# Quantised cross-attention product, normalisation and feed-forward with routed low-rank experts

A Trainium2 kernel in raw Bass, and a series of changes to it. Each change is traced through the code, then its result is given.

The kernel is written with one explicit program per engine and hand-placed semaphores. A first loop of `STEPS` = 32 steps brings x in through three `xt` slots, adds the attention result, splits each tile into two FP16 halves (`hi_of` on ACT, `lo_of` on DVE), and for the second batch stores the tile to `x_kept` from ACT's DMA queue, counted in `x_stored[n % 3]`. The feed-forward part then scales and splits each weight block (`w_sums`, `w_high`, `w_low`, `w_bound_of`, `w_scale_of`), multiplies on PE, and combines base and low-rank results in `lora_of` and `out_of`; the second batch uses seven products per pair of blocks. The three `xt` slots are reused by address: `hwT[1]` lies over slot 0, `u[2]` and `u[3]` over slot 1, and `sq` over slot 2. Semaphore waits are what keep the old readers of those bytes ahead of the new writers.

## The inputs

The reference program's inputs, by name, type and shape:

~~~text
x: float32 [2, 1024, 2048]
ctx_4096: float32 [2, 2048, 2048]
L0_xattn_x1_scale: float32 [1]
L0_xattn_x1_zp: float32 [1]
L0_xattn_x2_scale: float32 [1]
L0_xattn_x2_zp: float32 [1]
L0_ffn_W_base: float32 [2048, 2048]
L0_ffn_b_base: float32 [2048]
L0_ffn_W_router: float32 [8, 2048]
L0_ffn_lora_A: float32 [8, 16, 2048]
L0_ffn_lora_B: float32 [8, 2048, 16]
~~~

## The kernel

This version passes the check below. Parts that the changes do not touch are left out, as marked.

~~~python
import concourse.bass as bass
from concourse import mybir
from contextlib import ExitStack
FP32 = mybir.dt.float32
FP16 = mybir.dt.float16
I32 = mybir.dt.int32
U8 = mybir.dt.uint8
ALU = mybir.AluOpType
ACT = mybir.ActivationFunctionType
AX = mybir.AxisListType
P = 128
BATCH = 2
TOKENS = 1024
D = 2048
KT = D // P
JT = D // P
CH = 512
NC = TOKENS // CH
W3 = 342
NCH = 3
QW = NCH * W3
WIDTH = [W3, W3, TOKENS - 2 * W3]
NEED = [3, 6, 8]
RING = 4
NQ = 3
TT = TOKENS // P
E, R = 8, 16
AR = E * R + E
AR1 = AR + 1
EPS = 1e-5
ROUND = 1.5 * 2.0 ** 23
SQRT_D = 46.0
SCALING = 2.0
HALF = KT // 2
PAIRS = KT // 2
STEPS = BATCH * JT
GROUPS = [[0, 1, 2]] + [[n] for n in range(3, JT)] + [[JT, JT + 1]] + [[n] for n in range(JT + 2, STEPS)]
ORDER = [(0, 0), (1, 0), (0, 1), (2, 0), (1, 1), (2, 1), (0, 2), (1, 2), (2, 2)]
ORDER += [(n, c) for g in GROUPS[1:] for c in range(NCH) for n in g]
POS = {nc_: i for i, nc_ in enumerate(ORDER)}
ROWS = BATCH * TT
EXPONENT = 0x7F800000
UNITS = JT // 2
PRODUCTS = 7
HOLES = 4
W_SLOTS = 10
PLAIN = NC * JT
DIFF_AT = [2, 3, 5, 6, 8, 9, 11, 12]
FIRST_MADE = {13: (0, 1), 14: (2, 3, 4), 15: (5, 6)}
MADE = [(0, 0, 1), (1, 1, 1), (4, 2, 4), (2, 2, 4), (3, 0, 4), (5, 1, 1), (6, 3, 4)]
SUMS = (2, 3, 4, 5)
MADE_AT = {p: k for k, (p, _, _) in enumerate(MADE)}
QUARTERS = [(0, 0), (1, 1), (0, 1), (1, 0)]
TAKES = 7
QUARTER_AT = [0, 3, 5, 6]
FREED = [0, 1, 2, 3, 5, 6, 7]
def xattn_ffn(nc, x, xT, ctx, s1, z1, s2, z2, w_t, w_n, bias, ar, b_t, outT):
    es = ExitStack()
    with es:
        base = (nc.sbuf_base + 31) // 32 * 32
        at = {"top": base}
        def take(name, nbytes):
            at[name] = at["top"]
            at["top"] += (nbytes + 31) // 32 * 32
            return at[name]
        def place(name, shape, dtype, offset):
            return nc.alloc_sbuf_tensor_at(name, shape, dtype, offset=offset)
        def small(name, shape, dtype=FP32):
            n = 1
            for d in shape[1:]:
                n *= d
            return place(name, shape, dtype, take(name, n * (2 if dtype == FP16 else 4)))
        XB = [take(f"xb{b}", JT * 2 * TOKENS * 2) for b in range(BATCH)]
        Q = take("q", KT * QW * 2)
        C = take("c", 2 * KT * P * 4)
        CR = take("cr", NQ * KT * P * 2)
        CU = take("cu", KT * P)
        ACC = take("acc", TOKENS * 4)
        XT = take("xt", 3 * TOKENS * 4)
        x2p = [place(f"x2p{b}", [P, JT, 2, TOKENS], FP16, XB[b]) for b in range(BATCH)]
        q1T = [place("q1T0", [P, KT, QW], FP16, XB[1]), place("q1T1", [P, KT, QW], FP16, Q)]
        ROW_AT = [XB[0], XB[1] + KT * QW * 2]
        ROW_SLOTS = [7, 2]
# ... lines 84 to 94 left out
        w_f = [place(f"w_f{s}", [P, HALF, P], FP32, Q + 4 * KT * P * 2 + s * HALF * P * 4) for s in range(2)]
        w_r = place("w_r", [P, D // 2], FP32, Q + 4 * KT * P * 2 + 2 * HALF * P * 4)
        gt = place("gt", [P, TT, E, E], FP32, C)
        eq = place("eq", [P, TT, E, E], FP32, C + CH * 4)
# ... lines 99 to 110 left out
        HW_AT = [CU, XT]
        hwT = [[place(f"hwT{b}_{h}", [P, TOKENS], FP16, HW_AT[b] + h * TOKENS * 2) for h in range(2)] for b in range(BATCH)]
        TAIL = CU + 2 * TOKENS * 2
        b_f = [place(f"b_f{s}", [P, P], FP32, TAIL + s * P * 4) for s in range(2)]
        b_p = [[place(f"b_p{s}_{h}", [P, P], FP16, TAIL + 2 * P * 4 + (2 * s + h) * P * 2) for h in range(2)] for s in range(2)]
        U_AT = [Q + 7 * CH * 8, Q + 7 * CH * 8 + CH * 4, XT + 2 * CH * 4, XT + 3 * CH * 4]
        u = [place(f"u{s}", [P, CH], FP32, U_AT[s]) for s in range(4)]
        sq = [place(f"sq{s}", [P, CH], FP32, XT + (4 + s) * CH * 4) for s in range(2)]
        SLOT_AT = [Q + n * CH * 8 for n in (4, 5, 6, 0, 1, 2)]
# ... lines 120 to 143 left out
        bias_s = small("bias_s", [P, JT])
        wst = small("wst", [P, 2, 2, 4])
        w_max = small("w_max", [P, 2])
        w_exp = small("w_exp", [P, 2, 2])
# ... lines 148 to 157 left out
        def pc(i):
            return par[:, i:i + 1]
# ... lines 160 to 167 left out
        pair = [es.enter_context(nc.psum_tensor(f"pair{i}", [P, 2 * CH], FP32)) for i in range(4)]
        bank = [pair[i // 2][:, (i % 2) * CH:(i % 2 + 1) * CH] for i in range(8)]
        scratch = nc.dram_tensor("scratch", [8, P], FP32, kind="Internal").ap()
        x_kept = nc.dram_tensor("x_kept", [JT, P, TOKENS], FP32, kind="Internal").ap()
        xd_kept = nc.dram_tensor("xd_kept", [JT, P, 2, TOKENS], FP16, kind="Internal").ap()
        nat_rows = nc.dram_tensor("nat_rows", [BATCH, 3, TOKENS], FP32, kind="Internal").ap()
        def sem(name):
            return es.enter_context(nc.semaphore(name))
# ... lines 176 to 197 left out
        xt_landed = [sem(f"xt_landed{s}") for s in range(3)]
        x_stored = [sem(f"x_stored{s}") for s in range(3)]
        y_ready = sem("y_ready")
        y_taken = sem("y_taken")
        hi_done = sem("hi_done")
        sq_done = sem("sq_done")
        lo_done = sem("lo_done")
        acc_done = sem("acc_done")
        stat_ready = sem("stat_ready")
        ln_shift = sem("ln_shift")
        ar_landed = sem("ar_landed")
        ar_max = sem("ar_max")
        ar_scaled = sem("ar_scaled")
        ar_hi = sem("ar_hi")
        ar_lo = sem("ar_lo")
        asum_ready = sem("asum_ready")
        h_ready = sem("h_ready")
        nat_step = sem("nat_step")
        nat_std = sem("nat_std")
        route_step = sem("route_step")
        route_exp = sem("route_exp")
        hw_ready = sem("hw_ready")
        hw_step = sem("hw_step")
        nat_prev = sem("nat_prev")
        b_step = sem("b_step")
        pool_step = sem("pool_step")
        nat_ready = sem("nat_ready")
        h_step = sem("h_step")
        h_bound = sem("h_bound")
        h_spread = sem("h_spread")
        h_turned = sem("h_turned")
        h_split = sem("h_split")
        g_step = sem("g_step")
        nat_turned = sem("nat_turned")
        nat_copied = sem("nat_copied")
        nat_out = sem("nat_out")
        spread_landed = [sem(f"spread_landed{b}") for b in range(BATCH + 1)]
        wr_landed = sem("wr_landed")
        wf_landed = [sem(f"wf_landed{s}") for s in range(2)]
        b_landed = [sem(f"b_landed{s}") for s in range(2)]
        w_copied = sem("w_copied")
        w_summed = sem("w_summed")
        w_step = sem("w_step")
        w_bound = sem("w_bound")
        w_out = sem("w_out")
        w_in = sem("w_in")
        w_scaled = sem("w_scaled")
        w_hi = sem("w_hi")
        w_lo = sem("w_lo")
        g_ready = sem("g_ready")
        g_taken = sem("g_taken")
        u_step = sem("u_step")
        u_ready = sem("u_ready")
        stored = [sem(f"stored{s}") for s in range(4)]
        xr_landed = [sem(f"xr_landed{s}") for s in range(4)]
        lsc_ready = sem("lsc_ready")
        lora_taken = sem("lora_taken")
        xd_landed = sem("xd_landed")
        xd_step = sem("xd_step")
        xd_ready = sem("xd_ready")
        xd_hi = sem("xd_hi")
        xd_lo = sem("xd_lo")
        xd_stored = sem("xd_stored")
        xd_back = [sem(f"xd_back{s}") for s in range(4)]
        wq_landed = [sem(f"wq_landed{s}") for s in range(4)]
        us_step = sem("us_step")
        us_ready = sem("us_ready")
        wq_sum = sem("wq_sum")
        s_hi = sem("s_hi")
        s_lo = sem("s_lo")
        b2_landed = [sem(f"b2_landed{s}") for s in range(2)]
        b2_step = sem("b2_step")
        lsc2_ready = sem("lsc2_ready")
        product = sem("product")
        p1_copied = sem("p1_copied")
        c_taken = sem("c_taken")
        MEAN, VE, STD, RS, RSX, MR, SH, NSM = range(8)
        H_BANKS = [[6, 0, 1], [2, 3, 4]]
        def h_tile(b, t):
            return bank[H_BANKS[b][t // 3]][:, (t % 3) * AR1:(t % 3 + 1) * AR1]
        def nat_bank(b):
            return bank[(7, 0)[b]]
        def h_turned_bank(b, c):
            return bank[(6, 0)[c] if b == 0 else (2, 3)[c]]
        def base_bank(m):
            return bank[(5, 7, 6, 0)[m % 4]]
        def bound_bank(i):
            return bank[(4, 6, 6)[i]][:, 0:P]
        def h_bound_bank(b):
            return bank[(1, 0)[b]][:, 3 * P:4 * P]
        def lora_bank(m):
            return bank[(1, 4)[m % 2]] if m < PLAIN else bank[(1, 4, 0)[(m - PLAIN) % 3]]
        PRODUCT_BANK = [2, 3, 5, 7, 6]
        def product_bank(i, p):
            return bank[PRODUCT_BANK[(PRODUCTS * i + p) % 5]]
        def w_of(i, p, part):
            s = (PRODUCTS * i + p) % W_SLOTS
            if s < HOLES:
                return x2p[1][:, 2 * s:2 * s + 2, part, CH:TOKENS]
            return w_slot[s - HOLES][:, part, :, :]
        first, second = slice(0, CH), slice(CH, TOKENS)
        X_OF = [(x2p[1], 0, first), (x2p[1], HALF, first), (x2p[0], 0, first), (x2p[0], HALF, second),
                (x2p[0], 0, second), (x2p[1], HALF, second), (x2p[0], HALF, first)]
        XD_AT = [2, 3, 4, 6]
        def x_of(p, k, part):
            t, k0, half = X_OF[p]
            return t[:, k0 + k, part, half]
# ... lines 305 to 312 left out
        OUTS = PLAIN + 4 * UNITS
        def kept(n):
            return len([m for m in range(JT, n + 1) if m % 3 == n % 3])
        block = es.enter_context(nc.Block())
        @block.sync
        def _(sp):
# ... lines 319 to 324 left out
            def load_ctx(n):
                if n >= 2:
                    sp.wait_ge(ctx_bytes, n - 1)
                sp.dma_start(ctx_f[n % 2][:, :], ctx[n // JT, n % JT, :, :, :].rearrange("p k n -> p (k n)")).then_inc(ctx_landed[n % 2], 16)
            def load_xt(n):
                if n >= 3:
                    sp.wait_ge(sq_done, n - 2)
                    sp.wait_ge(lo_done, n - 2)
                    if n - 3 >= JT:
                        sp.wait_ge(x_stored[n % 3], 16 * kept(n - 3))
                b, j = n // JT, n % JT
                sp.dma_start(xt[n % 3][:, :], xT[j * P:(j + 1) * P, b * TOKENS:(b + 1) * TOKENS]).then_inc(xt_landed[n % 3], 16)
# ... lines 337 to 357 left out
            sp.dma_start(ar_f[:, :, :], ar).then_inc(ar_landed, 16)
            for n in range(3, STEPS):
                load_xt(n)
                if n + 3 < STEPS:
                    load_ctx(n + 3)
                if n % 2 and (n + 1) // 2 < TT:
                    load_rows(TT + (n + 1) // 2)
            def load_wr(j, s):
                if 2 * j + s:
                    sp.wait_ge(w_summed, 2 * j + s)
                sp.dma_start(w_r[:, :], w_n[j * P:(j + 1) * P, s * (D // 2):(s + 1) * (D // 2)]).then_inc(wr_landed, 16)
            def load_wf(j):
                for s in range(2):
                    if j:
                        sp.wait_ge(w_lo, 2 * j - 1 + s)
                    sp.dma_start(w_f[s][:, :, :], w_t[j, :, s * HALF:(s + 1) * HALF, :]).then_inc(wf_landed[s], 16)
            def load_b(j):
                if j >= 2:
                    sp.wait_ge(b_step, 4 * j - 4)
                sp.dma_start(b_f[j % 2][:, :], b_t[:, j * P:(j + 1) * P]).then_inc(b_landed[j % 2], 16)
            def rows_out(b):
                sp.wait_ge(nat_copied, b + 1)
                sp.dma_start(nat_rows[b].rearrange("m (t p) -> (m t) p", p=P), natT[:, b, :]).then_inc(nat_out, 16)
# ... lines 381 to 387 left out
            def load_x(m):
                b, j, c = out_at(m)
                sp.wait_ge(stored[m % 4], 16 * (m // 4))
                sp.dma_start(u[m % 4][:, :], x_kept[j, :, c * CH:(c + 1) * CH]).then_inc(xr_landed[m % 4], 16)
            def store(m):
                b, j, c = out_at(m)
                sp.wait_ge(u_ready, m + 1)
                sp.dma_start(outT[j * P:(j + 1) * P, b * TOKENS + c * CH:b * TOKENS + (c + 1) * CH], u[m % 4][:, :]).then_inc(stored[m % 4], 16)
# ... lines 396 to 405 left out
            def store_xd(k):
                sp.wait_ge(xd_lo, 2 * k + 2)
                for s in range(2):
                    sp.dma_start(xd_kept[k + UNITS * s, :, :, :], xd_p[s][:, :, :]).then_inc(xd_stored, 16)
            def load_wq(i, s):
                if i == 0:
                    sp.wait_ge(xd_stored, 32 * UNITS)
                elif s == 0:
                    sp.wait_ge(s_lo, PRODUCTS * (i - 1) + 5)
                elif s == 1:
                    sp.wait_ge(s_lo, PRODUCTS * (i - 1) + 6)
                elif s == 2:
                    sp.wait_ge(wq_sum, 4 * i)
                else:
                    sp.wait_ge(s_lo, PRODUCTS * i)
                sp.dma_start(w_q[s][:, :, :].rearrange("p h c -> p (h c)"),
                             w_t[i + UNITS * (s // 2), :, (s % 2) * HALF:(s % 2 + 1) * HALF, :].rearrange("p k o -> p (k o)")
                             ).then_inc(wq_landed[s], 16)
            def load_b2(i):
                if i:
                    sp.wait_ge(b2_step, 4 * i)
                else:
                    sp.wait_ge(b_step, 4 * JT)
                for s in range(2):
                    j = i + UNITS * s
                    sp.dma_start(b_f[s][:, :], b_t[:, j * P:(j + 1) * P]).then_inc(b2_landed[s], 16)
            sp.wait_ge(y_ready, len(ORDER))
            load_wr(0, 0)
            load_wf(0)
            load_wr(0, 1)
            sp.wait_ge(stat_ready, BATCH)
            load_b(0)
            load_b(1)
            load_wr(1, 0)
            load_wf(1)
            load_wr(1, 1)
            for n in range(STEPS - 3, STEPS):
                sp.wait_ge(x_stored[n % 3], 16 * kept(n))
            sp.wait_ge(lo_done, STEPS)
            sp.wait_ge(acc_done, STEPS)
            rows_out(0)
            rows_in(0, 0)
            rows_out(1)
            load_b(2)
            load_wr(2, 0)
            load_wf(2)
            load_wr(2, 1)
            load_wr(3, 0)
            load_wr(3, 1)
            store(0)
            for j in range(1, JT):
                if j + 2 < JT:
                    load_b(j + 2)
                    load_wf(j + 2)
                if j + 3 < JT:
                    load_wr(j + 3, 0)
                if j in DIFF_AT:
                    load_xd(DIFF_AT.index(j))
                if j == JT - 3:
                    for s in range(4):
                        load_wq(0, s)
                if j + 3 < JT:
                    load_wr(j + 3, 1)
                store(2 * j - 1)
                if j == JT - 1:
                    rows_in(1, 0)
                    load_x(PLAIN)
                    load_x(PLAIN + 1)
                    load_b2(0)
                if j in DIFF_AT:
                    store_xd(DIFF_AT.index(j))
                store(2 * j)
            for s in (0, 2, 1, 3):
                load_wq(1, s)
# ... lines 480 to 506 left out
        def _(act):
            A = nc.scalar
# ... lines 509 to 512 left out
            def ln_std_of(T):
                act.wait_ge(ln_var, T + 1)
                A.activation(std1[:, T:T + 1], lnt[:, T % 2, 0:1], ACT.Sqrt).then_inc(ln_std, 1)
# ... lines 516 to 529 left out
            def ctx_bytes_of(n):
                act.wait_ge(ctx_landed[n % 2], 16 * (n // 2 + 1))
                if n >= 1:
                    act.wait_ge(ctx_ready, n)
                A.activation(ctx_u[:, :], ctx_f[n % 2][:, :], ACT.Identity, bias=Z2, scale=IS2).then_inc(ctx_bytes, 1)
            def col_add_of(n):
                act.wait_ge(col_ready, n + 1)
                act.wait_ge(y_taken, POS[n, NCH - 1] + 1)
                A.activation(xt[n % 3][:, :], xt[n % 3][:, :], ACT.Identity, bias=colt[:, n % 2:n % 2 + 1]).then_inc(col_added, 1)
            def hi_of(n):
                b, j = n // JT, n % JT
                act.wait_ge(col_added, n + 1)
                if j == 0:
                    act.wait_ge(xscale_ready, b + 1)
                A.activation(x2p[b][:, j, 0, :], xt[n % 3][:, :], ACT.Copy, scale=xs[:, b, 0:1]).then_inc(hi_done, 1)
                if b:
                    act.dma_start(x_kept[j, :, :], xt[n % 3][:, :]).then_inc(x_stored[n % 3], 16)
            def sq_of(n):
                if n >= 1:
                    act.wait_ge(acc_done, n)
                A.activation(pair[2][:, :], xt[n % 3][:, :], ACT.Square).then_inc(sq_done, 1)
# ... lines 551 to 553 left out
            ln_std_of(1)
            ln_copy(0)
            ctx_bytes_of(0)
            for T in range(1, TT):
                if T + 1 < TT:
                    ln_std_of(T + 1)
                ln_bytes_of(T)
                if T >= 2:
                    ln_copy(T - 1)
                if T in (3, 5):
                    ctx_bytes_of(T // 2)
            ln_copy(TT - 1)
            ctx_bytes_of(3)
            ln_std_of(TT)
            ln_std_of(TT + 1)
            for n in range(STEPS):
                T = TT + n // 2
                if n % 2 == 0 and n >= 4 and T < ROWS:
                    ln_std_of(T)
                col_add_of(n)
                hi_of(n)
                sq_of(n)
                if n + 4 < STEPS:
                    ctx_bytes_of(n + 4)
                if n % 2 == 0 and T < ROWS:
                    ln_bytes_of(T)
                if n % 2 and T < ROWS:
                    ln_copy(T)
                if n == JT + 7:
                    act.wait_ge(ar_scaled, 1)
                    A.activation(ar_p[0][:, :, 0:AR], ar_f[:, :, :], ACT.Copy, scale=asc[:, 0:1]).then_inc(ar_hi, 1)
            def w_sums(j):
                if j >= 2:
                    act.wait_ge(w_bound, j - 1)
                for s in range(2):
                    act.wait_ge(wr_landed, 16 * (2 * j + s + 1))
                    A.activation(w_r[:, :], w_r[:, :], ACT.Copy, accum_out=wst[:, j % 2, s, 1:2]).then_inc(w_copied, 1)
                    act.wait_ge(w_copied, 2 * j + s + 1)
                    A.activation(w_r[:, :], w_r[:, :], ACT.Abs, accum_out=wst[:, j % 2, s, 0:1]).then_inc(w_summed, 1)
            def w_high(j):
                act.wait_ge(w_scaled, j + 1)
                if j >= 2:
                    act.wait_ge(g_ready, NC * (j - 1))
                for s in range(2):
                    act.wait_ge(wf_landed[s], 16 * (j + 1))
                    A.activation(w_p[j % 2][0][:, s * HALF:(s + 1) * HALF, :], w_f[s][:, :, :], ACT.Copy,
                                 scale=wsc[:, j, 0, 0:1]).then_inc(w_hi, 1)
            def lora_of(m):
                act.wait_ge(g_ready, m + 1)
                if m >= 2:
                    act.wait_ge(u_ready, m - 1)
                b, j, c = out_at(m)
                if b == 0:
                    act.wait_ge(lsc_ready, j + 1)
                    by = lsc[:, j % 4:j % 4 + 1]
                else:
                    i = j % UNITS
                    act.wait_ge(lsc2_ready, i + 1)
                    by = lsc2[:, i % 2, j // UNITS:j // UNITS + 1]
                A.activation(sq[m % 2][:, :], lora_bank(m)[:, :], ACT.Copy, scale=by).then_inc(lora_taken, 1)
            def xd_high(k):
                act.wait_ge(xd_ready, k + 1)
                if k:
                    act.wait_ge(xd_stored, 32 * k)
                for s in range(2):
                    A.activation(xd_p[s][:, 0, :], xd[s][:, :], ACT.Copy, scale=xsT[:, 0:1]).then_inc(xd_hi, 1)
            def s_high(i, k):
                p, s, by = MADE[k]
                g = PRODUCTS * i + p
                act.wait_ge(us_ready, i + 1)
                if k in SUMS:
                    act.wait_ge(wq_sum, 4 * i + SUMS.index(k) + 1)
                else:
                    act.wait_ge(wq_landed[s], 16 * (i + 1))
                if g >= W_SLOTS:
                    act.wait_ge(product, g - W_SLOTS + 1)
                elif g >= HOLES:
                    act.wait_ge(w_lo, 2 * JT)
                    act.wait_ge(g_ready, (0, 0, 0, PLAIN - 1, PLAIN - 1, PLAIN)[g - HOLES])
                else:
                    act.wait_ge(h_ready, BATCH * TT)
                A.activation(w_of(i, p, 0), w_q[s][:, :, :], ACT.Copy, scale=usc[:, i % 2, (3 if by == 4 else 2):(4 if by == 4 else 3)]).then_inc(s_hi, 1)
            def p1_copy(i):
                act.wait_ge(product, PRODUCTS * i + 1)
                if i:
                    act.wait_ge(c_taken, TAKES * i - 5)
                A.activation(p1c[:, :], product_bank(i, 0)[:, :], ACT.Copy).then_inc(p1_copied, 1)
            w_sums(0)
            w_high(0)
            for b in range(BATCH):
                act.wait_ge(nat_step, 4 * b + 3)
                A.activation(nv[:, b, 2, :], nv[:, b, 1, :], ACT.Sqrt).then_inc(nat_std, 1)
                act.wait_ge(route_step, 14 * b + 10)
                A.activation(ex[:, :, :], logit[:, :, :], ACT.Exp).then_inc(route_exp, 1)
                act.wait_ge(nat_turned, b + 1)
                A.activation(natT[:, b, :], nat_bank(b)[0:3 * TT, 0:P], ACT.Copy).then_inc(nat_copied, 1)
                if b == 0:
                    w_sums(1)
            def xd_load(s):
                k0, half, m = ((0, first, PLAIN - 2), (HALF, second, PLAIN), (0, second, PLAIN), (HALF, first, PLAIN - 2))[s]
                act.wait_ge(g_ready, m)
                act.wait_ge(u_step, 3 * m)
                for h in range(2):
                    act.dma_start(x2p[0][:, k0:k0 + HALF, h, half],
                                  xd_kept[k0:k0 + HALF, :, h, half].rearrange("j p t -> p j t")).then_inc(xd_back[s], 16)
            w_high(1)
            w_sums(2)
            for n in range(STEPS - 3, STEPS):
                act.wait_ge(x_stored[n % 3], 16 * kept(n))
            lora_of(0)
            w_sums(3)
            for j in range(1, JT):
                lora_of(2 * j - 1)
                if j + 1 < JT:
                    w_high(j + 1)
                if j == JT - 1:
                    act.wait_ge(xd_stored, 32 * UNITS)
                    xd_load(0)
                    xd_load(3)
                if j + 3 < JT:
                    w_sums(j + 3)
                if j in DIFF_AT:
                    xd_high(DIFF_AT.index(j))
                for k in FIRST_MADE.get(j, ()):
                    s_high(0, k)
                lora_of(2 * j)
            lora_of(PLAIN - 1)
            xd_load(1)
            xd_load(2)
            for i in range(UNITS):
                m = PLAIN + 4 * i
                more = i + 1 < UNITS
                if more:
                    s_high(i + 1, 0)
                    s_high(i + 1, 1)
                p1_copy(i)
                lora_of(m)
                if more:
                    s_high(i + 1, 2)
                    s_high(i + 1, 3)
                    s_high(i + 1, 4)
                lora_of(m + 1)
                if more:
                    s_high(i + 1, 5)
                lora_of(m + 2)
                if more:
                    s_high(i + 1, 6)
                lora_of(m + 3)
        @block.vector
        def _(dve):
            V = nc.vector
            def ln_stats_of(T):
# ... lines 706 to 754 left out
            def ctx_ready_of(n):
                dve.wait_ge(ctx_bytes, n + 1)
                if n >= NQ:
                    dve.wait_ge(y_ready, POS[n - NQ, NCH - 1] + 1)
                V.tensor_scalar(ctx_q[n % NQ][:, :, :].rearrange("p k n -> p (k n)"), ctx_u[:, :], LO2, None, ALU.add).then_inc(ctx_ready, 1)
# ... lines 760 to 772 left out
            def lo_of(n):
                b, j = n // JT, n % JT
                dve.wait_ge(hi_done, n + 1)
                V.scalar_tensor_tensor(x2p[b][:, j, 1, :], xt[n % 3][:, :], xs[:, b, 0:1], x2p[b][:, j, 0, :],
                                       ALU.mult, ALU.subtract).then_inc(lo_done, 1)
# ... lines 778 to 858 left out
            def ar_low():
                dve.wait_ge(ar_hi, 1)
                V.scalar_tensor_tensor(ar_p[1][:, :, 0:AR], ar_f[:, :, :], asc[:, 0:1],
                                       ar_p[0][:, :, 0:AR], ALU.mult, ALU.subtract).then_inc(ar_lo, 1)
# ... lines 863 to 879 left out
            for n in range(3, STEPS):
                T = TT + n // 2
                if n == JT + 1:
# ... lines 883 to 889 left out
                    continue
                if n + 2 < STEPS:
                    ctx_ready_of(n + 2)
                take_y(n, 0)
# ... lines 894 to 913 left out
                if n == JT + 8:
                    ar_low()
            lo_of(STEPS - 1)
            acc_of(STEPS - 1)
            def w_bound_of(j):
                w = wst[:, j % 2, :, :]
                dve.wait_ge(b_landed[j % 2], 16 * (j // 2 + 1))
                V.tensor_reduce(w[:, 0, 2:3], b_f[j % 2][:, :], AX.X, ALU.max, apply_absolute_value=True).then_inc(b_step, 1)
                dve.wait_ge(w_summed, 2 * j + 2)
                dve.wait_ge(b_step, 4 * j + 1)
                V.tensor_scalar(wsum[:, j:j + 1], w[:, 0, 1:2], w[:, 1, 1:2], -1.0, ALU.add, ALU.mult)
                V.tensor_scalar(w_max[:, 0:1], w[:, 0, 0:1], w[:, 1, 0:1], 1e-30, ALU.add, ALU.max)
                V.tensor_scalar(w_max[:, 1:2], w[:, 0, 2:3], 1e-30, None, ALU.max).then_inc(w_bound, 1)
            def w_scale_of(j):
                dve.wait_ge(w_in, 16 * (j + 1))
                V.tensor_reduce(w_exp[:, 0, :], spread[:, :].rearrange("p (q a) -> p a q", a=2), AX.X, ALU.max).then_inc(w_step, 1)
                dve.wait_ge(w_step, 2 * j + 1)
                V.tensor_scalar(w_exp[:, 0, :].bitcast(I32), w_exp[:, 0, :].bitcast(I32), EXPONENT, None, ALU.bitwise_and).then_inc(w_step, 1)
                dve.wait_ge(w_step, 2 * j + 2)
                V.reciprocal(w_exp[:, 1, :], w_exp[:, 0, :])
                V.tensor_scalar(wsc[:, j, 1, :], w_exp[:, 0, :], 2.0 ** -14, None, ALU.mult).then_inc(b_step, 1)
                dve.wait_ge(b_step, 4 * j + 2)
                V.tensor_scalar(wsc[:, j, 0, :], w_exp[:, 1, :], 2.0 ** 14, None, ALU.mult).then_inc(w_scaled, 1)
                dve.wait_ge(w_scaled, j + 1)
                if j >= 2:
                    dve.wait_ge(g_ready, NC * (j - 1))
                V.tensor_scalar(b_p[j % 2][0][:, :], b_f[j % 2][:, :], wsc[:, j, 0, 1:2], None, ALU.mult).then_inc(b_step, 1)
                dve.wait_ge(b_step, 4 * j + 3)
                V.scalar_tensor_tensor(b_p[j % 2][1][:, :], b_f[j % 2][:, :], wsc[:, j, 0, 1:2], b_p[j % 2][0][:, :],
                                       ALU.mult, ALU.subtract).then_inc(b_step, 1)
            def lora_scale_of(j):
                V.tensor_tensor(lsc[:, j % 4:j % 4 + 1], wsc[:, j, 1, 1:2], hsc[:, 0, 1:2], ALU.mult).then_inc(lsc_ready, 1)
            def w_low(j):
                for s in range(2):
                    dve.wait_ge(w_hi, 2 * j + s + 1)
                    V.scalar_tensor_tensor(w_p[j % 2][1][:, s * HALF:(s + 1) * HALF, :].rearrange("p k o -> p (k o)"),
                                           w_f[s][:, :, :].rearrange("p k o -> p (k o)"), wsc[:, j, 0, 0:1],
                                           w_p[j % 2][0][:, s * HALF:(s + 1) * HALF, :].rearrange("p k o -> p (k o)"),
                                           ALU.mult, ALU.subtract).then_inc(w_lo, 1)
# ... lines 953 to 1022 left out
                V.memset(red[:, 0:1], 0.0).then_inc(route_step, 1)
                dve.wait_ge(route_step, w + 11)
                V.scalar_tensor_tensor(ex[:, :, :].rearrange("p t e -> p (t e)"), rank[:, :, :].rearrange("p t e -> p (t e)"), 2.0,
                                       ex[:, :, :].rearrange("p t e -> p (t e)"), ALU.is_lt, ALU.mult).then_inc(route_step, 1)
                dve.wait_ge(route_step, w + 12)
                V.tensor_reduce(tile1[:, 0, :], ex[:, :, :], AX.X, ALU.add).then_inc(route_step, 1)
                dve.wait_ge(route_step, w + 13)
                V.reciprocal(tile1[:, 1, :], tile1[:, 0, :]).then_inc(route_step, 1)
                dve.wait_ge(route_step, w + 14)
                V.tensor_scalar(tile1[:, 1, :], tile1[:, 1, :], asc[:, 1:2], SCALING, ALU.mult, ALU.mult).then_inc(hw_step, 1)
                dve.wait_ge(hw_step, 2 * b + 1)
                V.tensor_tensor(ex[:, :, :], ex[:, :, :], tile1[:, 1, :].unsqueeze(2).to_broadcast([P, TT, E]), ALU.mult).then_inc(hw_step, 1)
                dve.wait_ge(hw_step, 2 * b + 2)
                for t in range(TT):
                    ins = V.tensor_tensor(cent[:, t, :, :], cent[:, t, :, :], ex[:, t, :].unsqueeze(2).to_broadcast([P, E, R]), ALU.mult)
                ins.then_inc(hw_ready, 1)
            def h_bound_of(b):
                dve.wait_ge(hw_ready, b + 1)
                V.tensor_reduce(h_max[:, 0:1], cent[:, :, :, :].rearrange("p t e r -> p (t e r)"), AX.X, ALU.max,
                                apply_absolute_value=True).then_inc(h_step, 1)
                dve.wait_ge(h_step, 6 * b + 1)
                V.tensor_scalar(h_max[:, 1:2], h_max[:, 0:1], 1e-30, None, ALU.max).then_inc(h_step, 1)
                dve.wait_ge(h_step, 6 * b + 2)
                V.tensor_copy(h_wide[:, :], h_max[:, 1:2].to_broadcast([P, P])).then_inc(h_bound, 1)
            def h_scale_of(b):
                dve.wait_ge(h_spread, b + 1)
                V.tensor_reduce(h_exp[:, 0:1], h_bound_bank(b), AX.X, ALU.max).then_inc(h_step, 1)
                dve.wait_ge(h_step, 6 * b + 3)
                V.tensor_scalar(h_exp[:, 0:1].bitcast(I32), h_exp[:, 0:1].bitcast(I32), EXPONENT, None, ALU.bitwise_and).then_inc(h_step, 1)
                dve.wait_ge(h_step, 6 * b + 4)
                V.reciprocal(h_exp[:, 1:2], h_exp[:, 0:1])
                V.tensor_scalar(hsc[:, b, 1:2], h_exp[:, 0:1], 2.0 ** -14, None, ALU.mult).then_inc(h_step, 1)
                dve.wait_ge(h_step, 6 * b + 5)
                V.tensor_scalar(hsc[:, b, 0:1], h_exp[:, 1:2], 2.0 ** 14, None, ALU.mult).then_inc(h_step, 1)
                dve.wait_ge(h_step, 6 * b + 6)
            def h_split_of(b):
                if b:
                    for n in range(STEPS - 3, STEPS):
                        dve.wait_ge(x_stored[n % 3], 16 * kept(n))
                for c in range(NC):
                    t = slice(c * CH, (c + 1) * CH)
                    n = NC * b + c
                    dve.wait_ge(h_turned, n + 1)
                    V.tensor_scalar(hwT[b][0][:, t], h_turned_bank(b, c)[:, :], hsc[:, b, 0:1], None, ALU.mult).then_inc(h_split, 1)
                    dve.wait_ge(h_split, 2 * n + 1)
                    V.scalar_tensor_tensor(hwT[b][1][:, t], h_turned_bank(b, c)[:, :], hsc[:, b, 0:1], hwT[b][0][:, t],
                                           ALU.mult, ALU.subtract).then_inc(h_split, 1)
            natural(0)
            route(0)
            h_bound_of(0)
            h_scale_of(0)
            lora_scale_of(0)
            h_split_of(0)
            w_bound_of(1)
            natural(1)
            route(1)
            h_bound_of(1)
            w_scale_of(1)
            lora_scale_of(1)
            w_low(1)
            h_scale_of(1)
            h_split_of(1)
            V.tensor_scalar(xsT[:, 0:1], xs[:, 1, 0:1], 0.25, None, ALU.mult)
            def out_of(m, src, by):
                b, j, c = out_at(m)
                t = slice(c * CH, (c + 1) * CH)
                o, s = u[m % 4], sq[m % 2]
                if m in (0, PLAIN, PLAIN + 1):
                    dve.wait_ge(spread_landed[m - PLAIN + 1 if m else 0], 16 * 3)
                if b == 0:
                    if m >= 4:
                        dve.wait_ge(stored[m % 4], 16 * (m // 4))
                    v = 3 * m
                    V.scalar_tensor_tensor(o[:, :], meanB[:, t], wsum[:, j:j + 1], shiftB[:, t], ALU.mult, ALU.add).then_inc(u_step, 1)
                    dve.wait_ge(u_step, v + 1)
# ... lines 1098 to 1112 left out
                V.scalar_tensor_tensor(o[:, :], s[:, :], bias_s[:, j:j + 1], o[:, :], ALU.add, ALU.add).then_inc(u_ready, 1)
            def plain_out(m):
                j = out_at(m)[1]
                out_of(m, base_bank(m), wsc[:, j, 1, 0:1])
            def xd_of(k):
                dve.wait_ge(xd_landed, 32 * (k + 1))
                V.tensor_tensor(xd[1][:, CH:TOKENS], xd[1][:, CH:TOKENS], xd[0][:, CH:TOKENS], ALU.subtract).then_inc(xd_step, 1)
                dve.wait_ge(xd_step, 3 * k + 1)
                V.tensor_tensor(xd[0][:, CH:TOKENS], xd[0][:, CH:TOKENS], xd[0][:, 0:CH], ALU.subtract).then_inc(xd_step, 1)
                dve.wait_ge(xd_step, 3 * k + 2)
                V.tensor_tensor(xd[0][:, 0:CH], xd[1][:, CH:TOKENS], xd[0][:, 0:CH], ALU.add).then_inc(xd_step, 1)
                dve.wait_ge(xd_step, 3 * k + 3)
                V.tensor_tensor(xd[1][:, 0:CH], xd[1][:, 0:CH], xd[0][:, 0:CH], ALU.subtract).then_inc(xd_ready, 1)
            def xd_low(k):
                for s in range(2):
                    dve.wait_ge(xd_hi, 2 * k + s + 1)
                    V.scalar_tensor_tensor(xd_p[s][:, 1, :], xd[s][:, :], xsT[:, 0:1], xd_p[s][:, 0, :], ALU.mult, ALU.subtract).then_inc(xd_lo, 1)
# ... lines 1130 to 1162 left out
            def make(i, k):
                if k in SUMS:
                    quarter_sum(i, k)
                s_low(i, k)
            def b2_of(i):
                dve.wait_ge(g_ready, PLAIN + 4 * i)
                for s in range(2):
                    j = i + UNITS * s
                    dve.wait_ge(b2_landed[s], 16 * (i + 1))
                    V.tensor_scalar(b_p[s][0][:, :], b_f[s][:, :], wsc[:, j, 0, 1:2], None, ALU.mult).then_inc(b2_step, 1)
                    dve.wait_ge(b2_step, 4 * i + 2 * s + 1)
                    V.scalar_tensor_tensor(b_p[s][1][:, :], b_f[s][:, :], wsc[:, j, 0, 1:2], b_p[s][0][:, :], ALU.mult, ALU.subtract).then_inc(b2_step, 1)
                    ins = V.tensor_tensor(lsc2[:, i % 2, s:s + 1], wsc[:, j, 1, 1:2], hsc[:, 1, 1:2], ALU.mult)
                ins.then_inc(lsc2_ready, 1)
            def take(i, k):
                dst, one, p = ((ct, p1c, 1), (u2, p1c, 2), (u3, u2, 3), (ct, u3, 4), (u2, u2, 4), (ct, u2, 5), (ct, u3, 6))[k]
                dve.wait_ge(product, PRODUCTS * i + p + 1)
                if k == 0:
                    dve.wait_ge(p1_copied, i + 1)
                if TAKES * i + k:
                    dve.wait_ge(c_taken, TAKES * i + k)
                if k in QUARTER_AT:
                    dve.wait_ge(g_taken, PLAIN + 4 * i + QUARTER_AT.index(k))
                V.tensor_tensor(dst[:, :], one[:, :], product_bank(i, p)[:, :], ALU.add).then_inc(c_taken, 1)
            def quarter_out(i, q):
                take(i, QUARTER_AT[q])
                dve.wait_ge(c_taken, TAKES * i + QUARTER_AT[q] + 1)
                if q == 1:
                    take(i, 4)
                out_of(PLAIN + 4 * i + q, ct, usc[:, i % 2, 4:5])
            w_bound_of(2)
            plain_out(0)
            for j in range(1, JT):
                if j + 1 < JT:
                    w_scale_of(j + 1)
                    lora_scale_of(j + 1)
                plain_out(2 * j - 1)
                if j + 1 < JT:
                    w_low(j + 1)
                if j + 2 < JT:
                    w_bound_of(j + 2)
                if j in DIFF_AT:
                    xd_of(DIFF_AT.index(j))
                    xd_low(DIFF_AT.index(j))
                if j in FIRST_MADE:
                    if j == JT - 3:
                        unit_scale(0)
                    for k in FIRST_MADE[j]:
                        make(0, k)
                plain_out(2 * j)
            b2_of(0)
            for i in range(UNITS):
                more = i + 1 < UNITS
                if more:
                    unit_scale(i + 1)
                if i:
                    quarter_out(i - 1, 3)
                else:
                    plain_out(PLAIN - 1)
                if more:
                    make(i + 1, 0)
                    make(i + 1, 1)
                quarter_out(i, 0)
                if more:
                    make(i + 1, 2)
                take(i, 1)
                if more:
                    make(i + 1, 3)
                    make(i + 1, 4)
                take(i, 2)
                if more:
                    make(i + 1, 5)
                quarter_out(i, 1)
                if more:
                    make(i + 1, 6)
                quarter_out(i, 2)
                if more:
                    b2_of(i + 1)
            quarter_out(UNITS - 1, 3)
        @block.gpsimd
        def _(pool):
            G = nc.gpsimd
# ... lines 1245 to 1261 left out
        def _(pe):
            M = nc.tensor
# ... lines 1264 to 1302 left out
            def turn_bound(i):
                pe.wait_ge(bound_wide, i + 1)
                M.transpose(bound_bank(i), spread[:, 0:P], identF[:, :]).then_inc(bound_turned, 1)
# ... lines 1306 to 1321 left out
            for n in range(3):
                chunk(n, 2)
            for n in range(3, STEPS):
                m = (n - 2) // 2
                if n == JT:
# ... lines 1327 to 1353 left out
            def turn_nat(b):
                pe.wait_ge(nat_ready, b + 1)
                M.transpose(nat_bank(b)[0:3 * TT, 0:P], nv[:, b, RSX:SH + 1, :].rearrange("p m t -> p (m t)"), identF[:, :]).then_inc(nat_turned, 1)
# ... lines 1357 to 1362 left out
            def turn_h_bound(b):
                pe.wait_ge(h_bound, b + 1)
                if b:
                    pe.wait_ge(nat_copied, 2)
                M.transpose(h_bound_bank(b), h_wide[:, :], identF[:, :]).then_inc(h_spread, 1)
            def h_products(b):
                for t in range(TT):
# ... lines 1370 to 1377 left out
                    if b == 0 and t == 3:
                        pe.wait_ge(y_taken, len(ORDER))
                        pe.wait_ge(col_ready, STEPS)
                    for q, (xh, ah) in enumerate(((0, 0), (1, 0), (0, 1))):
                        for k in range(KT):
# ... lines 1383 to 1385 left out
            h_products(0)
            pe.wait_ge(lo_done, STEPS)
            h_products(1)
            def lora(m, s, b, t):
                for q, (bh, hh) in enumerate(((0, 0), (0, 1), (1, 0))):
                    ins = M.matmul(lora_bank(m)[:, :], b_p[s][bh][:, :], hwT[b][hh][:, t], start=(q == 0), stop=(q == 2))
                ins.then_inc(g_ready, 1)
# ... lines 1393 to 1460 left out
def kernel(**inputs):
# ... lines 1462 to 1467 left out
    W = g["L0_ffn_W_base"]
# ... lines 1469 to 1482 left out
    for name, a in arrays.items():
        a = np.ascontiguousarray(a)
        feeds[f"in_{name}"] = a
        args.append(nc.dram_tensor(f"in_{name}", a.shape, mb.dt.from_np(a.dtype), kind="ExternalInput").ap())
    args.append(nc.dram_tensor("outT", (D, BATCH * TOKENS), mb.dt.float32, kind="ExternalOutput").ap())
# ... lines 1488 to 1492 left out
~~~

## The check

Each version is built for the chip and then run in the instruction-level simulator with its race detector on. The run must end, and the outputs must be finite and agree with the reference within bounds. A version can fail by a data race (a PSUM bank conflict among them), a semaphore race, a deadlock, NaN or inf, wrong values, a read of memory that it has not written, or a refusal by the build. The simulator fills memory that was never written with NaN and refuses most reads of bytes that still belong to an earlier tile.

## Change 1, to the kernel above

~~~diff
--- before.py
+++ after.py
@@ -658,14 +658,12 @@
                                   xd_kept[k0:k0 + HALF, :, h, half].rearrange("j p t -> p j t")).then_inc(xd_back[s], 16)
             w_high(1)
             w_sums(2)
-            for n in range(STEPS - 3, STEPS):
-                act.wait_ge(x_stored[n % 3], 16 * kept(n))
             lora_of(0)
             w_sums(3)
             for j in range(1, JT):
-                lora_of(2 * j - 1)
                 if j + 1 < JT:
                     w_high(j + 1)
+                lora_of(2 * j - 1)
                 if j == JT - 1:
                     act.wait_ge(xd_stored, 32 * UNITS)
                     xd_load(0)
@@ -1196,11 +1194,10 @@
                 if j + 1 < JT:
                     w_scale_of(j + 1)
                     lora_scale_of(j + 1)
-                plain_out(2 * j - 1)
-                if j + 1 < JT:
                     w_low(j + 1)
                 if j + 2 < JT:
                     w_bound_of(j + 2)
+                plain_out(2 * j - 1)
                 if j in DIFF_AT:
                     xd_of(DIFF_AT.index(j))
                     xd_low(DIFF_AT.index(j))
~~~

The change removes ACT's `x_stored` waits before `lora_of(0)`, and moves `w_high(j + 1)` on ACT and `w_low(j + 1)` and `w_bound_of(j + 2)` on DVE ahead of output `2 * j - 1`. Two things are to be checked: whether every store out of `xt[2]` has ended before `lora_of(0)` writes `sq[0]`, and whether the moved calls' waits can all be met without that output's `lora_of` and `plain_out`.

`sq[0]` starts at `XT + 4 * CH * 4`, 8192 bytes in, which is the third 4096-byte slot. `hi_of` stores from that slot at n = 17, 20, 23, 26 and 29, so `x_stored[2]` ends at 80. The sync queue waits for 80 ahead of `rows_out(0)` and issues `load_wr(2, 0)` later. On ACT, `w_sums(2)` precedes `lora_of(0)` and waits for `wr_landed` at 80, of which the four earlier loads give 64 and `load_wr(2, 0)` the rest. The stores have therefore ended.

In trip j, `w_high(j + 1)` needs `g_ready` at 2j, which `lora_of(2 * j - 1)` itself waits for and so cannot produce. Its `w_scaled` comes from `w_scale_of(j + 1)`, still ahead of `plain_out(2 * j - 1)`. Its `load_wf(j + 1)` needs `w_low(j)`, an earlier call. `w_low(j + 1)` needs only that `w_high`.

`w_bound_of(j + 2)` needs `load_b(j + 2)`, queued behind `store(2 * j - 2)`, and `w_sums(j + 2)`, which ACT runs one trip earlier, or before the loop for j = 1. Every wait is met without output 2j - 1.

Verdict: it passes the check.

Result: the version passed the check.

## Change 2, on top of change 1

~~~diff
--- before.py
+++ after.py
@@ -439,8 +439,8 @@
             load_wr(1, 0)
             load_wf(1)
             load_wr(1, 1)
-            for n in range(STEPS - 3, STEPS):
-                sp.wait_ge(x_stored[n % 3], 16 * kept(n))
+            for s in range(3):
+                sp.wait_ge(x_stored[s], 16 * len([n for n in range(JT, STEPS) if n % 3 == s]))
             sp.wait_ge(lo_done, STEPS)
             sp.wait_ge(acc_done, STEPS)
             rows_out(0)
~~~

The change rewrites the sync queue's three `x_stored` waits before `rows_out(0)` as a loop over slots that counts each slot's stores directly instead of calling `kept(n)`. Two things are to be checked: whether each slot's new total equals the increments that `hi_of` gives `x_stored[s]`, and whether all three slots' stores are still waited for before the sync queue's later loads reuse the `xt` bytes.

`hi_of` issues one store to `x_kept` for each n from 16 to 31, and each adds 16 to `x_stored[n % 3]`. Slot 0 takes n = 18, 21, 24, 27, 30; slot 1 takes 16, 19, 22, 25, 28, 31; slot 2 takes 17, 20, 23, 26, 29. The new list over `range(JT, STEPS)` counts 5, 6 and 5, so the waits ask for 80, 96 and 80. These are the full totals, and `kept(30)`, `kept(31)` and `kept(29)` give the same three counts.

The loop visits slots 0, 1, 2 where the old one visited 2, 0, 1, and all three waits still stand before `rows_out(0)`. The Trainium skill's page "DMA: Bandwidth & Descriptors" says a semaphore wait happens on the issuing sequencer before dispatch, so each later `dma_start` of this queue follows all three. That includes `load_x`, whose targets `u[2]` and `u[3]` lie over slot 1. It also includes `load_wr(2, 0)`, through which `w_sums(2)` on ACT follows the stores before `sq[0]` is written over slot 2. Slots 0 and 1, which DVE writes first through `hwT[1]` and `out_of`, keep DVE's own waits in `h_split_of`.

Verdict: it passes the check.

Result: the version passed the check.

## Change 3, on top of change 2

~~~diff
--- before.py
+++ after.py
@@ -658,6 +658,8 @@
                                   xd_kept[k0:k0 + HALF, :, h, half].rearrange("j p t -> p j t")).then_inc(xd_back[s], 16)
             w_high(1)
             w_sums(2)
+            for n in range(STEPS - 3, STEPS):
+                act.wait_ge(x_stored[n % 3], 16 * kept(n))
             lora_of(0)
             w_sums(3)
             for j in range(1, JT):
~~~

The change adds waits on ACT for the last store of each `x_stored` slot, placed between `w_sums(2)` and `lora_of(0)`. Two things are to be checked: whether the counts from `kept(n)` are reached by stores that ACT has issued before these waits, and whether nothing those stores need to complete depends on ACT work placed after them, such as `lora_of(0)` or `w_sums(3)`.

`hi_of` runs for all 32 steps and issues its sixteen stores, n = 16 to 31, inside ACT's `STEPS` loop, ahead of `w_sums(0)`. `kept(29)` and `kept(30)` are 5 and `kept(31)` is 6, so the added waits ask for 80 on slot 2, 80 on slot 0 and 96 on slot 1. Each store adds 16, which gives exactly these totals, and ACT has issued every one of them before it reaches the waits.

Each store reads its `xt` slot after `hi_of` has waited for `col_added` at n + 1, and writes `x_kept`. The Trainium skill's page "DMA: Bandwidth & Descriptors" states that DMA engines do not wait on semaphores, so a stopped ACT sequencer does not hold a store already issued. `lora_of(0)` writes `sq[0]` and `w_sums(3)` works on `w_r`; neither feeds a store to `x_kept`.

Just before, `w_sums(2)` passes `wr_landed` at 80 only with `load_wr(2, 0)` landed, and the sync queue issues that load behind its own waits for 80, 96 and 80. The counts already stand when ACT arrives, so no circle forms.

Verdict: it passes the check.

Result: the version passed the check.

## Change 4, on top of change 2

~~~diff
--- before.py
+++ after.py
@@ -235,7 +235,6 @@
         wr_landed = sem("wr_landed")
         wf_landed = [sem(f"wf_landed{s}") for s in range(2)]
         b_landed = [sem(f"b_landed{s}") for s in range(2)]
-        w_copied = sem("w_copied")
         w_summed = sem("w_summed")
         w_step = sem("w_step")
         w_bound = sem("w_bound")
@@ -587,8 +586,7 @@
                     act.wait_ge(w_bound, j - 1)
                 for s in range(2):
                     act.wait_ge(wr_landed, 16 * (2 * j + s + 1))
-                    A.activation(w_r[:, :], w_r[:, :], ACT.Copy, accum_out=wst[:, j % 2, s, 1:2]).then_inc(w_copied, 1)
-                    act.wait_ge(w_copied, 2 * j + s + 1)
+                    A.activation(w_r[:, :], w_r[:, :], ACT.Copy, accum_out=wst[:, j % 2, s, 1:2])
                     A.activation(w_r[:, :], w_r[:, :], ACT.Abs, accum_out=wst[:, j % 2, s, 0:1]).then_inc(w_summed, 1)
             def w_high(j):
                 act.wait_ge(w_scaled, j + 1)
@@ -1054,9 +1052,6 @@
                 V.tensor_scalar(hsc[:, b, 0:1], h_exp[:, 1:2], 2.0 ** 14, None, ALU.mult).then_inc(h_step, 1)
                 dve.wait_ge(h_step, 6 * b + 6)
             def h_split_of(b):
-                if b:
-                    for n in range(STEPS - 3, STEPS):
-                        dve.wait_ge(x_stored[n % 3], 16 * kept(n))
                 for c in range(NC):
                     t = slice(c * CH, (c + 1) * CH)
                     n = NC * b + c
~~~

The change deletes the `w_copied` semaphore with its wait between the two activations in `w_sums`, and removes DVE's `x_stored` waits from `h_split_of`. Two things are to be checked: whether the `ACT.Abs` pass is ordered after the in-place `ACT.Copy` pass has written `w_r`, and whether the stores reading `xt[0]` are ordered before `h_split_of(1)` writes `hwT[1]`.

In `w_sums` the `ACT.Copy` pass reads and rewrites all 1024 columns of `w_r`, and the `ACT.Abs` pass reads the same columns. `act.wait_ge(w_copied, 2 * j + s + 1)` stood between them. Without it they are neighbours on ACT's queue, and the wait on `wr_landed` orders only the load. Issue order is not completion: the Trainium skill's page "ScalarE: Activation LUTs" measures that back-to-back ACTIVATEs overlap by about 93 ns. `Abs` can therefore read `w_r` before `Copy` has finished writing it, a data race from j = 0, s = 0. `Copy` writes back the values it read, so old and new bytes of `w_r` should hold the same numbers; what is broken is the detector's rule.

`hwT[1]` covers slot 0, whose n = 30 store takes `x_stored[0]` to 80, while `load_xt(30)` waited only for 64. The sync queue's wait for 80 comes after `load_b(1)` and `load_wr(1, 1)`, which feed `w_bound_of(1)`. This is a second race, met later: `w_bound_of(1)` needs `w_summed` at 4, so both passes of `w_sums(0)` precede `h_split_of(1)`.

Verdict: it fails with a data race.

Result: the version failed with a data race.

~~~text
RaceCondition: Single-core race (core 0)
READ(w_r_89) without proper synchronization with prior op WRITE(w_r_89) which is Activation instruction #199, but this READ is only synchronized with Activation instructions through #195.
Prior Instruction I-1336 : ACT Activation wait:S[wr_landed]>=16 out=[dt.float32@w_r_89_set:[[1024, 128], [1, 1024]], dt.float32@wst_157_set+1:[[16, 128], [1, 1]]] in=[dt.float32@w_r_89_set:[[1024, 128], [1, 1024]], 0, 1, 0] func=ActivationFunctionType.Copy 
Current Instruction I-1337 : ACT Activation out=[dt.float32@w_r_89_set:[[1024, 128], [1, 1024]], dt.float32@wst_157_set:[[16, 128], [1, 1]]] in=[dt.float32@w_r_89_set:[[1024, 128], [1, 1024]], 0, 1, 0] func=ActivationFunctionType.Abs  update:S[w_summed]++1
~~~
